# A change to a kernel

A Trainium2 kernel in raw Bass. Each change is traced through the code before it is run; then its result is given, and at the end why.

## The inputs

From the reference program:

~~~python
kernel_name = 'mk_gnn_preln_d1_gnn_r8_af5081'
_drawn_inputs = setup_inputs
def setup_inputs(seed: int=0):
    np.random.seed(seed)
    _w = jnp.asarray
    def _rec_inputs():
        import jax
        import jax.numpy as jnp
        _gk = jax.random.key(seed)
        x = -0.000202 + 1 * jax.random.normal(jax.random.fold_in(_gk, 1), (12500, 128), jnp.float32)
        src = jax.random.randint(jax.random.fold_in(_gk, 2), (200000,), 0, 12500, jnp.int32)
        dst = jax.random.randint(jax.random.fold_in(_gk, 3), (200000,), 0, 12500, jnp.int32)
        _o = jnp.argsort(dst, stable=True)
        src = src[_o]
        dst = dst[_o]
        return (x, src, dst)
    x, src, dst = _rec_inputs()
    def _L0_gnn_setup():
        import jax, jax.numpy as jnp
        import numpy as np
        N, E, F, H, L = (6250, 75000, 128, 128, 5)
        key = jax.random.key(seed)
        ks = jax.random.split(key, 16)
        s = 1.0 / np.sqrt(H)
        u = lambda k, shape: jax.random.uniform(k, shape, jnp.float32, -s, s)
        return {'x': jax.random.normal(ks[0], (N, F), jnp.float32), 'edge_index': jax.random.randint(ks[1], (2, E), 0, N, jnp.int64), 'enc_w1': u(ks[2], (H, F)), 'enc_b1': u(ks[3], (H,)), 'enc_w2': u(ks[4], (H, H)), 'enc_b2': u(ks[5], (H,)), 'conv_w': u(ks[6], (L, H, H)), 'gru_wih': u(ks[7], (3 * H, H)), 'gru_whh': u(ks[8], (3 * H, H)), 'gru_bih': u(ks[9], (3 * H,)), 'gru_bhh': u(ks[10], (3 * H,)), 'dec_w1': u(ks[11], (H, H)), 'dec_b1': u(ks[12], (H,)), 'dec_w2': u(ks[13], (F, H)), 'dec_b2': u(ks[14], (F,))}
    _L0_gnn_all = _L0_gnn_setup()
    _L0_gnn_in = {k: v for k, v in _L0_gnn_all.items() if k in ('enc_w1', 'enc_b1', 'enc_w2', 'enc_b2', 'conv_w', 'gru_wih', 'gru_whh', 'gru_bih', 'gru_bhh', 'dec_w1', 'dec_b1', 'dec_w2', 'dec_b2')}
    del _L0_gnn_all
    return {'x': x, 'src': src, 'dst': dst, 'L0_gnn_enc_w1': _L0_gnn_in['enc_w1'], 'L0_gnn_enc_b1': _L0_gnn_in['enc_b1'], 'L0_gnn_enc_w2': _L0_gnn_in['enc_w2'], 'L0_gnn_enc_b2': _L0_gnn_in['enc_b2'], 'L0_gnn_conv_w': _L0_gnn_in['conv_w'], 'L0_gnn_gru_wih': _L0_gnn_in['gru_wih'], 'L0_gnn_gru_whh': _L0_gnn_in['gru_whh'], 'L0_gnn_gru_bih': _L0_gnn_in['gru_bih'], 'L0_gnn_gru_bhh': _L0_gnn_in['gru_bhh'], 'L0_gnn_dec_w1': _L0_gnn_in['dec_w1'], 'L0_gnn_dec_b1': _L0_gnn_in['dec_b1'], 'L0_gnn_dec_w2': _L0_gnn_in['dec_w2'], 'L0_gnn_dec_b2': _L0_gnn_in['dec_b2']}
def setup_inputs(seed=0):
    import zlib
    import numpy as np
    out = dict(_drawn_inputs(seed))
    spreads = {}
    factors = {'L0_gnn_enc_w1': 3.444,
     'L0_gnn_enc_b1': 5.835,
     'L0_gnn_enc_w2': 3.867,
     'L0_gnn_enc_b2': 9.198,
     'L0_gnn_conv_w': 4.2,
     'L0_gnn_gru_wih': 2.715,
     'L0_gnn_gru_whh': 21.298,
     'L0_gnn_gru_bih': 200.0,
     'L0_gnn_gru_bhh': 200.0,
     'L0_gnn_dec_b1': 8.0,
     'L0_gnn_dec_b2': 4.985}
    for name, (base, spread) in spreads.items():
        noise = np.random.default_rng([zlib.crc32(name.encode()), seed]).standard_normal(out[name].shape)
        drawn = base * np.exp(spread * noise) if base else spread * noise
        out[name] = jnp.asarray(drawn.astype(out[name].dtype))
    for name, factor in factors.items():
        out[name] = (out[name] * factor).astype(out[name].dtype)
    return out
~~~

## The kernel

This version passes the check below. Parts that the changes do not touch are left out, as marked.

~~~python
from contextlib import ExitStack
import concourse.bass as bass
from concourse import mybir
P = 128
F32 = mybir.dt.float32
F32R = mybir.dt.float32r
BF16 = mybir.dt.bfloat16
FP16 = mybir.dt.float16
U8 = mybir.dt.uint8
I16 = mybir.dt.int16
I32 = mybir.dt.int32
ALU = mybir.AluOpType
ACT = mybir.ActivationFunctionType
AX_X = mybir.AxisListType.X
N_NODES = 12500
N_EDGES = 200000
LAYERS = 5
H = 128
EPS = 1e-5
X_PARTS = 4
CHUNK = 512
J = CHUNK // P
CHUNKS = -(-N_NODES // CHUNK)
LAST = CHUNKS - 1
LAST_J = -(-(N_NODES - LAST * CHUNK) // P)
NODES_PAD = LAST * CHUNK + LAST_J * P
BLOCKS = NODES_PAD // P
TILES = -(-N_EDGES // P)
GT = 8
GROUPS = -(-TILES // GT)
GROUP_NODES = NODES_PAD // GROUPS
# ... lines 32 to 37 left out
STEPS = CHUNK // GROUP_NODES
ITER_TILES = STEPS * GT
TAIL_GROUPS = GROUPS - LAST * STEPS
# ... lines 41 to 43 left out
SUM_COLS = CHUNK + MARGIN
DENSE_CHUNKS = 13
PAIRS = LAST - DENSE_CHUNKS
EARLY = 12
FIRST_PAIRS = 6
FIRST_STRIPS = (7, 8, 9, 10, 11, 6)
# ... lines 50 to 57 stand in the diff
PORTION = 2 * PIECE
STRIP_UNITS = PIECES * len(UNITS)
RING_UNITS = 2 * len(UNITS)
SUB = 4
SUBS = DENSE_CHUNKS * CHUNK // SUB
QUARTER = 128
QUARTERS = CHUNK // QUARTER
SET = 4
SET_PAIRS = SET // 2
PAIR_NODES = 2 * SUB
CHUNK_PAIRS = CHUNK // PAIR_NODES
CHUNK_SETS = CHUNK_PAIRS // SET_PAIRS
STEP_SETS = CHUNK_SETS // STEPS
G_LAST = 7
# ... lines 72 to 79 stand in the diff
WIN_ROWS = N_EDGES // GRAIN + 8
FIRST_COLS = -(-TILE_COLS // P)
# ... lines 82 to 100 left out
N_FLAGS = 5
# ... lines 102 to 105 left out
def in_stages(*stages, between=None):
    for number in range(CHUNKS + len(stages) - 1):
        for s in reversed(range(len(stages))):
            chunk = number - s
# ... lines 110 to 116 left out
class Stage:
    def __init__(self, number):
        self.number = number
        self.layer = max(0, number - 1)
        self.building, self.first_strips = number == 0, number == 1
        self.c0 = EARLY if self.building else 0 if self.first_strips else DENSE_CHUNKS
        first = (0, 0) if self.first_strips else (self.c0 - 1, STEPS - 1)
        end = (FIRST_PAIRS, 0) if self.first_strips else (LAST, TAIL_GROUPS - 1)
        self.n_strips = 0 if self.building else FIRST_PAIRS if self.first_strips else DENSE_CHUNKS
        self.groups = [divmod(g, STEPS) for g in range(first[0] * STEPS + first[1], end[0] * STEPS + end[1] + 1)]
# ... lines 127 to 133 left out
        self.group = sum(len(e.groups) for e in earlier) - (first[0] * STEPS + first[1])
        self.half = sum(e.halves for e in earlier) - (2 * first[0] + first[1] // SLOTS)
        self.iteration = sum(e.staged for e in earlier) - first[0]
        self.moved = sum(e.moves for e in earlier)
        self.move0 = self.moved + (1 if self.first_strips else -self.c0)
# ... lines 139 to 166 stand in the diff
        if not isinstance(c, int):
            at = self.c0 + 1
            return c * (2 * 16 * GT) + (self.gathered(at, s) - at * 2 * 16 * GT)
        slot = s % SLOTS
        return 16 * (self.tiles_before[slot] + sum(tiles_of(*g) for g in self.groups if g <= (c, s) and g[1] % SLOTS == slot))
    def strip_chunk(self, i):
        return FIRST_STRIPS[i] if self.first_strips else i
    def number_of(self, chunk):
# ... lines 175 to 181 stand in the diff
            return 2 * FIRST_PORTIONS[min(1, self.layer - 1)][p // 2] + p % 2
        return p
    def unit(self, i, p, u):
        return (i + self.strips) * STRIP_UNITS + (p * len(UNITS) + u)
# ... lines 186 to 189 left out
def gnn(nc, x, src, dst, dst_next, firsts, group_firsts, dst_rows, windows, weights, biases, dec_b2, out):
# ... lines 191 to 201 left out
    with ctx:
# ... lines 203 to 225 left out
        running = sb("running", [P, SUM_COLS])
        chunk_sum = sb("chunk_sum", [P, CHUNK])
        strip_sum = sb("strip_sum", [P, CHUNK])
        h_old = [sb("h_old0", [P, CHUNK]), sb("h_old1", [P, CHUNK])]
# ... lines 230 to 370 left out
        chunk_moved = sem("chunk_moved")
        h_loaded = [sem("h_loaded0"), sem("h_loaded1")]
# ... lines 373 to 422 left out
        def _(sp):
# ... lines 424 to 459 left out
            def load_old(c, j, buffer, last_use):
                if last_use is not None:
                    sp.wait_ge(gru, 5 * last_use + 3)
                    turn(last_use)
                sp.dma_start(h_old[buffer][:, 0:j * P], states[c, :, 0:j * P]).then_inc(h_loaded[buffer], 16)
            def new_state(layer, v, n, c, j):
                if layer < LAYERS - 1:
                    store_state(c, j, gru, 5 * v + 5)
                else:
                    load_x(n, c, j)
            def new_table(layer, v, n, c, j):
                if layer < LAYERS - 1:
                    store_table((layer + 1) % 2, v + CHUNKS, c, j)
                else:
                    store_out(n, c, j)
# ... lines 475 to 477 left out
            def load_piece(k, i, p):
                wait(sp, expanded, (i + k.strips) * STRIP_UNITS + (p - 2) * len(UNITS) + len(UNITS))
                turn(i)
                at = k.piece(i, p) * PIECE * QUARTER
                rows = adjacency.rearrange("(i q) p e -> i p q e", q=4)[k.strip_chunk(i), :, :, at:at + PIECE * QUARTER]
                sp.dma_start(raw[:, p % 2, :, :], rows).then_inc(raw_loaded[p % 2], 16)
            def load_portion(layer, portion, stored):
                sp.wait_ge(table_stored, 16 * (CHUNKS * layer + stored + 1))
                a = portion * PORTION
                sp.dma_start(parts[:, a:a + PORTION, :, :].rearrange("p k i f -> p k (i f)").bitcast(F32),
                             table[layer % 2][a * P:(a + PORTION) * P, :].rearrange("(k p) f -> p k f", p=P)).then_inc(parts_loaded[portion], 16)
            def last_chunk_of(portion):
                return min(LAST, ((portion + 1) * PORTION - 1) // J)
            def building(k):
# ... lines 492 to 510 left out
                for p in range(2):
                    load_piece(Stage(1), 0, p)
                for portion in range(QUARTERS + 1, PORTIONS):
                    load_portion(0, portion, LAST)
            def next_portion(k, portion):
                if k.layer < LAYERS - 1:
# ... lines 517 to 610 stand in the diff
                    wait(sp, gru, 5 * (v - 1) + 3)
                    sp.sem_inc(turns[3], 1)
                    wait(sp, g_turned, v)
                    sp.dma_start(h_old[0][:, 0:j * P], states[c, :, 0:j * P]).then_inc(h_loaded[0], 16)
# ... lines 615 to 617 left out
                for layer in range(LAYERS):
# ... lines 619 to 621 left out
                    sp.wait_ge(g_scattered[layer], 16 * TILES)
                    one_chunk(layer, 0, J)
# ... lines 624 to 630 stand in the diff
            n_consts = [0]
# ... lines 632 to 660 left out
            def gather_half(k, c, half, steps):
                pool.wait_ge(src_staged, c * 2 + (k.half + half + 1))
                pool.sem_inc(turns[0], 1)
                for s in steps:
# ... lines 665 to 667 left out
                    for t in range(tiles_of(c, s)):
                        at = s * GT + t
                        nc.gpsimd.indirect_dma_start(
                            messages[:, slot, t, :, :].rearrange("p i f -> p (i f)").bitcast(F32), None, table[k.layer % 2],
                            bass.IndirectOffsetOnAxis(ap=src_stage[:, at:at + 1], axis=0)).then_inc(gathered[slot], 16)
# ... lines 673 to 682 left out
            def strips(k):
                with pool.Fori(0, FIRST_PAIRS) as c:
                    both_halves(k, c)
                gather_half(k, FIRST_PAIRS, 0, [0])
# ... lines 687 to 714 left out
        def _(act):
# ... lines 716 to 747 left out
            def gates(v, j):
                n = j * P
                act.wait_ge(gates_ps, 4 * v + 1)
                wait(act, gru, 5 * v)
                nc.scalar.activation(gate_r[:, 0:n], r_ps[:, 0:n], ACT.Sigmoid, bias=b_rz[:, R:R + 1]).then_inc(gates_rz, 1)
                act.wait_ge(gates_ps, 4 * v + 2)
                nc.scalar.activation(gate_z[:, 0:n], z_ps[:, 0:n], ACT.Sigmoid, bias=b_rz[:, Z:Z + 1]).then_inc(gates_rz, 1)
# ... lines 755 to 758 left out
            def make_table(v, j, rows=table_ps):
                act.wait_ge(table_sum, v + (CHUNKS + 1))
                act.wait_ge(table_stored, 16 * (v + CHUNKS))
                nc.scalar.activation(by_half[:, 0:j, 0, :], by_tile(rows, j), ACT.Copy).then_inc(table_hi, 1)
# ... lines 763 to 773 left out
            def count_edges(q):
# ... lines 775 to 779 left out
                at = q % Q_PAIRS * PAIR_NODES
# ... lines 781 to 784 left out
            def building(k):
# ... lines 786 to 797 left out
            def expand(k, i, p):
                for u, (a, e) in enumerate(UNITS):
                    unit = k.unit(i, p, u)
                    act.wait_ge(raw_loaded[p % 2], k.pieces_loaded(i, p))
                    wait(act, unit_used, unit - (RING_UNITS - 1))
                    of = raw[:, p % 2, :, a * QUARTER:e * QUARTER].rearrange("p q (k d) -> p k q d", d=QUARTER)
                    to = counts[:, p % 2, a:e, :].rearrange("p k (q d) -> p k q d", d=QUARTER)
                    nc.scalar.activation(to, of, ACT.Copy).then_inc(expanded, 1)
            def strip_done(k, i):
                act.wait_ge(unit_used, (i + k.strips + 1) * STRIP_UNITS)
                nc.scalar.activation(strip_sum[:, :], strip_ps[:, :], ACT.Copy).then_inc(strip_out, 1)
            def chunk_step(layer, t, v, n, j):
# ... lines 810 to 816 left out
                if t == 4:
# ... lines 818 to 860 stand in the diff
                    if p == 0 and i > 0:
                        strip_done(k, i - 1)
                def gru_steps(step):
# ... lines 864 to 882 stand in the diff
                    v = c + layer * CHUNKS
                    gates(v, j)
                    candidate(v, j)
                    if layer < LAYERS - 1:
                        make_table(v, j)
# ... lines 888 to 891 left out
                for layer in range(LAYERS):
                    one_chunk(layer, 0, J)
# ... lines 894 to 900 stand in the diff
            def done(instruction):
# ... lines 902 to 923 left out
            def stats_of(c, j):
                for t in range(j):
                    last = ops.bn_stats(stats[:, bass.ds(c * J + t, 1), :].rearrange("p a s -> p (a s)"),
# ... lines 927 to 941 left out
            ops.scalar_tensor_tensor(out=ln_b, in0=ln_a, scalar=0.25, in1=ln_b, op0=ALU.mult, op1=ALU.add).then_inc(ln_var, 1)
            dve.wait_ge(ln_std, 1)
            done(ops.reciprocal(rstd, ln_b))
            def normalize(c, j):
# ... lines 946 to 951 left out
                last.then_inc(normed, 1)
# ... lines 953 to 1025 left out
            def stage(k, c):
                wait(dve, selected, c * STEPS + k.group)
                ops.tensor_copy(dst_stage[:, :], dst_rel[:, bass.ds(c * ITER_TILES, ITER_TILES)]).then_inc(dst_staged, 1)
                dve.wait_ge(dst_staged, c + (k.iteration + 1))
            def select(k, c, s):
                wait(dve, placed, c * STEPS + (k.group + s - 1))
                n = tiles_of(c, s)
                at = s * GT
                ops.tensor_tensor(selection[:, s % 2, 0:n, :], on_each(cols_ps[s % 2].bitcast(BF16), n),
                                  along(dst_stage[:, at:at + n], ROWS), ALU.is_equal).then_inc(selected, 1)
            def select_next(k, c, s, end):
                if s + 1 < STEPS:
                    if not (isinstance(c, int) and c == LAST and s + 1 >= end):
                        select(k, c, s + 1)
                else:
                    stage(k, c + 1)
                    select(k, c + 1, 0)
            def stage_src(c, half):
                n = SLOTS * GT
                at = half * n
                ops.tensor_copy(src_stage[:, at:at + n], src_all[:, bass.ds(c * ITER_TILES + at, n)]).then_inc(src_staged, 1)
            def combine(k, c, s):
                g = c * STEPS + (k.group + s)
                wait(dve, placed, g)
                ops.tensor_scalar(place[:, :], numbers[:, :], place_cols[:, bass.ds(c * STEPS + s, 1)], None, ALU.is_equal)
                dve.wait_ge(summed, g + 1)
                ops.tensor_reduce(rows[:, :], agg_ps[s % 2][:, 0:2 * H].rearrange("p (i f) -> p f i", i=2), AX_X, ALU.add).then_inc(combined, 1)
                if (s + 1) % SLOTS == 0 and not (isinstance(c, int) and c == LAST):
                    stage_src(c + 1, s // SLOTS)
# ... lines 1055 to 1072 left out
            def add_previous(k, c, s, sum_used):
                if s > 0:
                    add(k, c, s - 1, sum_used)
                else:
                    add(k, c - 1, STEPS - 1)
            def add_first_dense(k, c):
                g = (c - 1) * STEPS + (k.group + STEPS - 1)
                dve.wait_ge(placed, g + 1)
                wait(dve, agg_added, 2 * g)
                ops.tensor_copy(running[:, 0:MARGIN], placed_ps[(STEPS - 1) % 2][:, OLD:WINDOW]).then_inc(agg_added, 2)
            def add_second_dense(k, c):
                g = c * STEPS + k.group
                dve.wait_ge(placed, g + 1)
                wait(dve, agg_added, 2 * g)
                ops.tensor_tensor(running[:, 0:MARGIN], running[:, 0:MARGIN], placed_ps[0][:, MARGIN:OLD], ALU.add).then_inc(agg_added, 1)
                ops.tensor_copy(running[:, MARGIN:MARGIN + GROUP_NODES], placed_ps[0][:, OLD:WINDOW]).then_inc(agg_added, 1)
# ... lines 1089 to 1106 left out
            def after_candidate(layer, v, n, j, h):
# ... lines 1108 to 1123 left out
                ops.tensor_tensor(h_new[:, 0:to], diff[:, 0:to], gate_n[:, 0:to], ALU.add).then_inc(gru, 1)
            def add_bias(n, j):
                dve.wait_ge(dec2_done, n + 1)
                dve.wait_ge(table_stored, 16 * CHUNKS * LAYERS)
                wait(dve, out_stored, 16 * n)
                ops.tensor_tensor(by_tile(out_stage, j), by_tile(dec_ps, j), on_each(b2_all[:, :], j), ALU.add).then_inc(dec_biased, 1)
            def add_x(n, j):
                dve.wait_ge(dec_sig, n + 1)
                dve.wait_ge(x_again, 16 * (n + 1))
                ops.tensor_tensor(out_stage[:, 0:j * P], out_stage[:, 0:j * P], x_stage[:, 0:j * P], ALU.add).then_inc(out_ready, 1)
            def one_hots(m):
# ... lines 1135 to 1139 left out
                last.then_inc(hot, 1)
            def building(k):
# ... lines 1142 to 1153 left out
                for step in range(BUILD_STEPS):
# ... lines 1155 to 1158 left out
                    middle = a + (e - a + 1) // 2
# ... lines 1160 to 1179 left out
            def chunk_step(layer, t, v, n, j, h):
# ... lines 1181 to 1186 left out
                    low_halves(v + CHUNKS, j)
                if t == 5 and last_layer:
# ... lines 1189 to 1256 stand in the diff
                    g = G_STEPS * t
                    if not (isinstance(t, int) and t == 0):
                        dve.wait_ge(g_scattered[layer], 16 * t)
                    elif layer > 0:
# ... lines 1261 to 1267 left out
                    ops.tensor_tensor(tile_messages, tile_halves[:, 0:H], tile_halves[:, H:2 * H], ALU.add).then_inc(g_step[layer], 1)
# ... lines 1269 to 1271 left out
                    ops.tensor_reduce(tile_dup, tile_before, AX_X, ALU.add).then_inc(g_step[layer], 1)
# ... lines 1273 to 1278 left out
                    ops.tensor_tensor(tile_index, tile_row, tile_dst, ALU.add).then_inc(g_step[layer], 1)
                    dve.wait_ge(g_product[layer], 2 * t + 2)
                    ops.tensor_copy(tile_sums, agg_ps[1][:, 0:H]).then_inc(g_step[layer], 1)
                def one_chunk(layer, c, j):
# ... lines 1283 to 1285 left out
                    ops.tensor_copy(chunk_sum[:, 0:n], agg_ps[0][:, 0:n]).then_inc(g_agg, 1)
# ... lines 1287 to 1293 left out
                for layer in range(LAYERS):
# ... lines 1295 to 1298 left out
                        one_tile(layer, t)
                    one_chunk(layer, 0, J)
# ... lines 1301 to 1307 stand in the diff
            pe.wait_ge(consts, N_CONSTS)
            for i in range(FIRST_COLS):
                pe.wait_ge(hot_limits, i + 1)
                for d in range(DENSE_CHUNKS):
                    last = mm(agg_ps[0][:, d:d + 1], before_limit[i % 2][:, d * P:(d + 1) * P], ones_bf[:, :],
                              start=(i == 0 and d == 0), stop=(i == FIRST_COLS - 1 and d == DENSE_CHUNKS - 1), skip_group_check=True)
                last.then_inc(limit_sum, 1)
            pe.wait_ge(loaded, 16 * N_LOADS)
            mm(dec_ps[:, 0:H], ones_all[0:1, :], b2_row, start=True, stop=True).then_inc(b2_sum, 1)
            def rows_of(target, lhs, weight, j):
                for t in range(j):
                    last = mm(target[:, t * H:(t + 1) * H], lhs[:, t * P:(t + 1) * P], weight, start=True, stop=True)
                return last
            def transposes(c, j):
                pe.wait_ge(normed, c + 1)
                wait(pe, xT_ready, c)
                for t in range(j):
                    last = nc.tensor.transpose(tr_ps[:, t * P:(t + 1) * P], x_norm[:, t * H:(t + 1) * H], identity[:, :])
                last.then_inc(transposed, 1)
# ... lines 1327 to 1342 left out
            for i in range(N_FLAGS):
                last = mm(agg_ps[1][0:1, 0:1], flags[:, i:i + 1], ones_all[:, 0:1], start=(i == 0), stop=(i == N_FLAGS - 1))
            last.then_inc(flags_sum, 1)
            for i in range(KEY_BANKS):
# ... lines 1347 to 1352 left out
                last.then_inc(keys_turned, 1)
            def sum_group(k, c, s):
# ... lines 1355 to 1363 left out
                last.then_inc(summed, 1)
            def place_group(k, c, s):
                pe.wait_ge(combined, c * STEPS + (k.group + s + 1))
                mm(placed_ps[s % 2], rows[:, :], place[:, :], start=True, stop=True, skip_group_check=True).then_inc(placed, 1)
# ... lines 1368 to 1378 left out
            def gate_n_input(v, j, a):
                n = j * P
                pe.wait_ge(gates_rz, 2 * v + 1)
                mm(r_ps[:, 0:n], wblock(W_IH + N), a[:, 0:n], start=True, stop=True).then_inc(gates_ps, 1)
# ... lines 1383 to 1397 left out
            def make_table(layer, v, j, rows=table_ps):
                pe.wait_ge(gru, 5 * v + 5)
                pe.wait_ge(table_out, v + CHUNKS)
                rows_of(rows, h_new, wblock(W_CONV + layer + 1), j).then_inc(table_sum, 1)
# ... lines 1402 to 1409 left out
            def build_counts(m):
                pe.wait_ge(hot, m + 1)
                for t in range(SET):
# ... lines 1413 to 1415 left out
                    if t % 2 == 1:
                        last.then_inc(built, 1)
# ... lines 1418 to 1435 left out
            def sum_piece(k, i, p):
                at_first = isinstance(i, int) and i == 0
                for u, (a, e) in enumerate(UNITS):
# ... lines 1439 to 1442 left out
                    if p == 0 and u == 0:
                        wait(pe, strip_out, i + k.strips)
                    pe.wait_ge(expanded, k.unit(i, p, u) + 1)
                    for at in range(a, e):
                        block = k.piece(i, p) * PIECE + at
                        for half in range(2):
                            last = mm(strip_ps, parts[:, block, half, :], counts[:, p % 2, at, :],
                                      start=(p == 0 and at == 0 and half == 0), stop=(p == PIECES - 1 and at == PIECE - 1 and half == 1))
                    last.then_inc(unit_used, 1)
            def chunk_step(k, t, kind, d, v, n):
                last_layer = k.layer == LAYERS - 1
                a = (strip_sum, chunk_sum)[kind]
                if t == 1:
                    complete = ((strip_out, d + (k.strips + 1)), (chunk_moved, d * 2 + 2 * (k.move0 + k.c0 + 1)))[kind]
                    gates(v, J, a, complete, h_old[kind], (h_loaded[kind], k.old_loaded(d, kind)))
                if t == 2:
                    gate_n_input(v, J, a)
                if t == 4:
# ... lines 1461 to 1546 stand in the diff
                    pe.wait_ge(g_step[layer], G_STEPS * t + 2)
                    mm(agg_ps[0][:, 0:P], ones_all[:, :], tile_diag, start=True, stop=True).then_inc(g_product[layer], 1)
                    pe.wait_ge(g_step[layer], G_STEPS * t + 4)
                    mm(agg_ps[1][:, 0:H], tile_equal, tile_messages, start=True, stop=True).then_inc(g_product[layer], 1)
                def one_chunk(layer, c, j):
# ... lines 1552 to 1554 left out
                    for t in range(j):
                        last = nc.tensor.transpose(agg_ps[0][:, t * P:(t + 1) * P], sum_rows[:, t * H:(t + 1) * H], identity[:, :])
                    last.then_inc(g_turned, 1)
# ... lines 1558 to 1564 left out
                for layer in range(LAYERS):
# ... lines 1566 to 1568 left out
                    one_chunk(layer, 0, J)
# ... lines 1570 to 1576 stand in the diff
           L0_gnn_gru_whh, L0_gnn_gru_bih, L0_gnn_gru_bhh, L0_gnn_dec_w1, L0_gnn_dec_b1, L0_gnn_dec_w2, L0_gnn_dec_b2):
# ... lines 1578 to 1580 left out
    def padded(index, filler, n):
# ... lines 1582 to 1617 left out
~~~

## The check

Each version is built for the chip and then run in the instruction-level simulator with its race detector on. The run must end, and the outputs must be finite and agree with the reference within bounds. A version can fail by a data race, a semaphore race, a deadlock, NaN or inf, wrong values, a read of memory that it has not written, or a refusal by the build. The simulator fills memory that was never written with NaN and refuses most reads of bytes that still belong to an earlier tile. The race detector takes semaphore waits and drains, with what follows from them, as order. Queue order serves between TensorE's matmuls and transposes, except in the row-tile case below; on another engine it does not order a compute instruction's write after an earlier compute instruction's read, whatever the distance. It also counts as data races, when nothing orders them, two engines on one PSUM bank and 32-partition quadrant, reads included; two matmuls from different row tiles of one tiling mode into one bank and quadrant; and two Pool instructions in which different Q7 cores both read or both write the same 16 partitions, the cores being counted from each operand's start partition. A wait on an engine's compute instruction covers its earlier compute instructions. Most reads of SBUF or PSUM bytes last written under another tensor's name are refused, padding included.

## Change 1, to the kernel above

~~~diff
--- before.py
+++ after.py
@@ -50,8 +50,8 @@
 PIECE = 7
 PIECES = BLOCKS // PIECE
 UNITS = ((0, 4), (4, 7))
-FIRST_PORTIONS = ((0, 2, 3, 4, 5, 6, 1), (0, 1, 2, 4, 5, 3, 6))
-AHEAD, FRONT = (0, 6), (8, 12)
+FIRST_PORTIONS = ((2, 4, 5, 6, 3, 0, 1), (0, 1, 2, 4, 5, 3, 6))
+AHEAD, FRONT = (10, 6), (12, 12)
 LIGHT = 7
 STEP_PIECES = ((0, 1), (2,), (3, 4), (5, 6), (7, 8), (9,), (10, 11), (12, 13))
 PORTIONS = PIECES // 2
@@ -72,8 +72,6 @@
 SETS = DENSE_CHUNKS * CHUNK_SETS
 BUILD_STEPS = GROUPS - EARLY * STEPS
 HOTS = 3
-LAYER_STEPS = GROUPS - DENSE_CHUNKS * STEPS
-LAYER_PIECES = DENSE_CHUNKS * PIECES
 Q_PAIRS = QUARTER // PAIR_NODES
 KEYS = BLOCKS * SUB
 GRAIN = 16
@@ -139,28 +137,49 @@
         self.strips = sum(e.n_strips for e in earlier)
         self.old = [sum(e.old_loads[i] for e in earlier) for i in range(2)]
         self.tiles_before = [sum(tiles_of(c, s) for e in earlier for c, s in e.groups if s % SLOTS == slot) for slot in range(SLOTS)]
-        if number > 1:
+        self.steps = len(self.groups) - (0 if self.first_strips else 1)
+        self.pieces = self.n_strips * PIECES
+        if number > 0:
             self.spread_gru()
     def pieces_to(self, step):
-        kind, end = min(1, self.layer - 1), LAYER_STEPS - LIGHT
+        front, end = 0 if self.first_strips else FRONT[min(1, self.layer - 1)], self.steps - LIGHT
         if step < end:
-            return FRONT[kind] + -(-(LAYER_PIECES - FRONT[kind]) * (step + 1) // end)
-        return LAYER_PIECES + (0 if self.layer == LAYERS - 1 else min(AHEAD[1], step + 1 - end))
+            return front + -(-(self.pieces - front) * (step + 1) // end)
+        if self.first_strips:
+            return self.pieces + min(AHEAD[0], 2 * (step + 1 - end))
+        return self.pieces + (0 if self.layer == LAYERS - 1 else min(AHEAD[1], step + 1 - end))
     def pieces_at(self, step):
-        before = AHEAD[min(1, self.layer - 1)] if step < 0 else self.pieces_to(step - 1)
+        before = self.pieces_to(step - 1) if step >= 0 else 0 if self.first_strips else AHEAD[min(1, self.layer - 1)]
         return [divmod(m, PIECES) for m in range(before, self.pieces_to(step))]
     def strip_end(self, i):
-        return next(t for t in range(-1, LAYER_STEPS) if self.pieces_to(t) >= (i + 1) * PIECES)
+        return next(t for t in range(-1, self.steps) if self.pieces_to(t) >= (i + 1) * PIECES)
     def spread_gru(self):
-        ready = [(self.strip_end(i) + 2, i) for i in range(DENSE_CHUNKS)]
-        ready += [((d + 1) * STEPS + (2 if d < PAIRS - 1 else 1), DENSE_CHUNKS + d) for d in range(PAIRS)]
+        ready = [(self.strip_end(i) + 2, self.strip_chunk(i)) for i in range(self.n_strips)]
+        if self.first_strips:
+            ready += [(2, LAST)] + [((d + 1) * STEPS + (2 if d < FIRST_PAIRS - 1 else 1), d) for d in range(FIRST_PAIRS)]
+        else:
+            ready += [((d + 1) * STEPS + (2 if d < PAIRS - 1 else 1), DENSE_CHUNKS + d) for d in range(PAIRS)]
+            ready += [(self.steps, LAST)]
         self.gru_at, at = {}, -3
-        for step, chunk in sorted(ready) + [(LAYER_STEPS, LAST)]:
+        for step, chunk in sorted(ready):
             at = self.gru_at[chunk] = max(step, at + 3)
         self.order = sorted(self.gru_at, key=lambda chunk: self.gru_at[chunk])
-        for i in range(DENSE_CHUNKS - 1):
-            assert self.gru_at[i] + 1 <= self.strip_end(i + 1)
-        assert self.gru_at[LAST - 1] + 3 == self.gru_at[LAST] == LAYER_STEPS
+        for i in range(self.n_strips - 1):
+            assert self.gru_at[self.strip_chunk(i)] + 1 <= self.strip_end(i + 1)
+        assert self.gru_at[self.order[-1]] == self.steps
+    def gru_number(self, chunk):
+        return self.v - (1 if self.first_strips else 0) + self.order.index(chunk)
+    def strip_of(self, chunk):
+        return next((i for i in range(self.n_strips) if self.strip_chunk(i) == chunk), None)
+    @property
+    def portions(self):
+        return FIRST_PORTIONS[0 if self.first_strips else 1]
+    def portion_at(self, portion):
+        free = next(t for t in range(self.steps) if self.pieces_to(t) >= (self.n_strips - 1) * PIECES + 2 * portion + 2)
+        chunks = range(portion * PORTION // J, min(LAST, ((portion + 1) * PORTION - 1) // J) + 1)
+        return max([free + 1] + [self.gru_at[c] + 5 for c in chunks if c in self.gru_at and (c != LAST or not self.first_strips)])
+    def buffer_of(self, chunk):
+        return 0 if chunk == LAST or self.strip_of(chunk) is not None else 1
     def active(self, step):
         return [(chunk, step - self.gru_at[chunk] + 1) for chunk in self.order if 1 <= step - self.gru_at[chunk] + 1 <= G_LAST]
     def gathered(self, c, s):
@@ -175,7 +194,7 @@
         if self.layer == 0:
             if chunk >= EARLY:
                 return chunk - EARLY
-            return self.v + (2 * FIRST_STRIPS.index(chunk) if chunk in FIRST_STRIPS else 2 * chunk + 1)
+            return self.gru_number(chunk)
         return self.order.index(chunk)
     def piece(self, i, p):
         if self.number > 1 and isinstance(i, int) and i == 0:
@@ -517,94 +536,46 @@
                     sp.wait_ge(unit_used, (k.strips + k.n_strips - 1) * STRIP_UNITS + (portion + 1) * 2 * len(UNITS))
                     stored = max(k.number_of(c) for c in range(portion * PORTION // J, last_chunk_of(portion) + 1))
                     load_portion(k.layer + 1, portion, stored)
-            def strips(k):
-                c0, n_strips = k.c0, k.n_strips
-                def step_pieces(i, s):
-                    for p in STEP_PIECES[s]:
-                        if p + 2 < PIECES:
-                            load_piece(k, i, p + 2)
-                        elif i < n_strips - 1:
-                            load_piece(k, i + 1, p + 2 - PIECES)
-                        else:
-                            load_piece(Stage(k.number + 1), 0, p + 2 - PIECES)
-                def iteration(i):
-                    v = i * 2 + (k.v - 2)
-                    for s in range(STEPS):
-                        step_pieces(i, s)
-                        if s == 0 and i > 1:
-                            new_state(0, v - 1, None, i + (c0 - 2), J)
-                        if s == 1:
-                            if i > 0:
-                                load_old(i + (c0 - 1), J, 1, v - 1 if i > 1 else None)
-                            if i > 1:
-                                new_table(0, v - 1, None, i + (c0 - 2), J)
-                        if s == 4 and i > 0:
-                            new_state(0, v, None, k.strip_chunk(i - 1), J)
-                            load_old(k.strip_chunk(i), J, 0, v)
-                        if s == 5 and i > 0:
-                            new_table(0, v, None, k.strip_chunk(i - 1), J)
-                        if s == 6 and i == 0:
-                            new_state(0, k.v - 1, None, LAST, LAST_J)
-                            load_old(k.strip_chunk(0), J, 0, k.v - 1)
-                            new_table(0, k.v - 1, None, LAST, LAST_J)
-                        if i == n_strips - 1:
-                            for portion, at in ((0, 3), (2, 5), (3, 7)):
-                                if at == s:
-                                    next_portion(k, portion)
-                for i in range(n_strips):
-                    iteration(i)
-                d = n_strips - 1
-                v = k.v + 2 * d
-                new_state(0, v - 1, None, c0 + d - 1, J)
-                load_old(c0 + d, J, 1, v - 1)
-                new_table(0, v - 1, None, c0 + d - 1, J)
-                next_portion(k, 4)
-                new_state(0, v, None, k.strip_chunk(d), J)
-                new_table(0, v, None, k.strip_chunk(d), J)
-                next_portion(k, 5)
-                next_portion(k, 6)
-                new_state(0, v + 1, None, c0 + d, J)
-                new_table(0, v + 1, None, c0 + d, J)
-                next_portion(k, 1)
             def layers(k):
                 layer, c0 = k.layer, k.c0
                 last_layer = layer == LAYERS - 1
                 following = None if last_layer else Stage(k.number + 1)
                 def load_after(i, p):
                     i, p = divmod(i * PIECES + p + 2, PIECES)
-                    if i < DENSE_CHUNKS:
+                    if i < k.n_strips:
                         load_piece(k, i, p)
                     elif following:
-                        load_piece(following, i - DENSE_CHUNKS, p)
+                        load_piece(following, i - k.n_strips, p)
                 def states_and_tables(step):
                     for chunk, t in k.active(step):
-                        v, n, j = k.v + k.order.index(chunk), k.order.index(chunk), LAST_J if chunk == LAST else J
+                        v, n, j = k.gru_number(chunk), k.order.index(chunk), LAST_J if chunk == LAST else J
+                        strip = k.strip_of(chunk)
                         if t == 4:
                             new_state(layer, v, n, chunk, j)
-                            if chunk < DENSE_CHUNKS - 1:
-                                load_old(chunk + 1, J, 0, v)
-                            if chunk == DENSE_CHUNKS - 1:
+                            if chunk == LAST and k.first_strips:
+                                load_old(k.strip_chunk(0), J, 0, v)
+                            elif strip is not None and strip + 1 < k.n_strips:
+                                load_old(k.strip_chunk(strip + 1), J, 0, v)
+                            elif strip is not None and not k.first_strips:
                                 load_old(LAST, LAST_J, 0, v)
-                            if DENSE_CHUNKS <= chunk < LAST - 1:
+                            elif strip is None and chunk + 1 < (FIRST_PAIRS if k.first_strips else LAST):
                                 load_old(chunk + 1, J, 1, v)
                         if t == (7 if last_layer else 5):
                             new_table(layer, v, n, chunk, j)
-                load_old(0, J, 0, k.v - 1)
+                if not k.first_strips:
+                    load_old(0, J, 0, k.v - 1)
                 for i, p in k.pieces_at(-1):
                     load_after(i, p)
-                for step in range(LAYER_STEPS + G_LAST):
-                    if step < LAYER_STEPS:
+                for step in range(k.steps + G_LAST):
+                    if step < k.steps:
                         for i, p in k.pieces_at(step):
                             load_after(i, p)
                     if step == 1:
-                        load_old(c0, J, 1, k.v - 1)
+                        load_old(c0, J, 1, None if k.first_strips else k.v - 1)
                     states_and_tables(step)
-                    for portion in (0, 1, 2, 4, 5):
-                        if k.pieces_to(step - 2) < (DENSE_CHUNKS - 1) * PIECES + 2 * portion + 2 <= k.pieces_to(step - 1):
+                    for portion in k.portions:
+                        if k.portion_at(portion) == step:
                             next_portion(k, portion)
-                    if step == k.gru_at[DENSE_CHUNKS - 1] + 5:
-                        next_portion(k, 3)
-                next_portion(k, 6)
             def general():
                 def one_chunk(layer, c, j):
                     v = c + layer * CHUNKS
@@ -624,7 +595,7 @@
                     with sp.Fori(1, LAST) as c:
                         one_chunk(layer, c, J)
                     one_chunk(layer, LAST, LAST_J)
-            choose(sp, general, building, strips, layers)
+            choose(sp, general, building, layers, layers)
             sp.wait_ge(out_stored, 16 * CHUNKS)
         @block.gpsimd
         def _(pool):
@@ -818,43 +789,11 @@
                     (relu_first(n, j) if last_layer else make_table(v, j))
                 if t == 6 and last_layer:
                     sigmoid_out(n, j)
-            def strips(k):
-                def middle(i, s, v):
-                    if s == 0 and i > 0:
-                        strip_done(k, i - 1)
-                    if i == 0 and 2 <= s <= 5:
-                        chunk_step(0, s - 1, k.v - 1, None, LAST_J)
-                    if i > 1 and s < 3:
-                        chunk_step(0, s + 4, v - 1, None, J)
-                    if i > 0 and s != 3 and 1 <= s <= 6:
-                        chunk_step(0, s, v, None, J)
-                    if i > 0 and s in (5, 6):
-                        chunk_step(0, s - 4, v + 1, None, J)
-                for i in range(k.n_strips):
-                    v = i * 2 + (k.v - 2)
-                    for s in range(STEPS):
-                        pieces = STEP_PIECES[s]
-                        for p in pieces[:-1]:
-                            expand(k, i, p)
-                        if len(pieces) > 1:
-                            middle(i, s, v)
-                        expand(k, i, pieces[-1])
-                        if len(pieces) == 1:
-                            middle(i, s, v)
-                strip_done(k, k.n_strips - 1)
-                v = k.v + 2 * (k.n_strips - 1)
-                chunk_step(0, 4, v - 1, None, J)
-                chunk_step(0, 1, v, None, J)
-                chunk_step(0, 2, v, None, J)
-                chunk_step(0, 1, v + 1, None, J)
-                chunk_step(0, 4, v, None, J)
-                chunk_step(0, 2, v + 1, None, J)
-                chunk_step(0, 4, v + 1, None, J)
             def layers(k):
                 layer = k.layer
                 following = None if layer == LAYERS - 1 else Stage(k.number + 1)
                 def widen(i, p):
-                    if i < DENSE_CHUNKS:
+                    if i < k.n_strips:
                         expand(k, i, p)
                     else:
                         expand(following, 0, p)
@@ -864,19 +803,19 @@
                     active = k.active(step)
                     for chunk, t in active:
                         if t != 3:
-                            chunk_step(layer, t, k.v + k.order.index(chunk), k.order.index(chunk), LAST_J if chunk == LAST else J)
+                            chunk_step(layer, t, k.gru_number(chunk), k.order.index(chunk), LAST_J if chunk == LAST else J)
                     for chunk, t in active:
                         if t == 3:
-                            chunk_step(layer, t, k.v + k.order.index(chunk), k.order.index(chunk), LAST_J if chunk == LAST else J)
+                            chunk_step(layer, t, k.gru_number(chunk), k.order.index(chunk), LAST_J if chunk == LAST else J)
                 for i, p in k.pieces_at(-1):
                     widen(i, p)
-                for step in range(LAYER_STEPS):
+                for step in range(k.steps):
                     for i, p in k.pieces_at(step):
                         widen(i, p)
-                    if not following and step == LAYER_STEPS - LIGHT:
+                    if not following and step == k.steps - LIGHT:
                         strip_done(k, DENSE_CHUNKS - 1)
                     gru_steps(step)
-                for step in range(LAYER_STEPS, LAYER_STEPS + G_LAST):
+                for step in range(k.steps, k.steps + G_LAST):
                     gru_steps(step)
             def general():
                 def one_chunk(layer, c, j):
@@ -894,7 +833,7 @@
                     with act.Fori(1, LAST) as c:
                         one_chunk(layer, c, J)
                     one_chunk(layer, LAST, LAST_J)
-            choose(act, general, building, strips, layers)
+            choose(act, general, building, layers, layers)
         @block.vector
         def _(dve):
             n_prep = [0]
@@ -1189,68 +1128,47 @@
                     add_bias(n, j)
                 if t == 6 and last_layer:
                     add_x(n, j)
-            def strips(k):
-                def iteration(i):
-                    v = i * 2 + (k.v - 2)
-                    for s in range(STEPS):
-                        select_next(k, i, s, STEPS)
-                        if s == 1 and i == 0:
-                            add_restart(k, k.v - 2)
-                        elif s > 0 or i > 0:
-                            add_previous(k, i, s, sum_used=k.v - 1 if i < 2 else v - 1)
-                        combine(k, i, s)
-                        if i == 0 and 2 <= s <= 5:
-                            chunk_step(0, s - 1, k.v - 1, None, LAST_J, h_old[0])
-                        if i > 1 and s < 3:
-                            chunk_step(0, s + 4, v - 1, None, J, h_old[1])
-                        if i > 0 and s < 7:
-                            chunk_step(0, s, v, None, J, h_old[0])
-                        if i > 0 and s > 4:
-                            chunk_step(0, s - 4, v + 1, None, J, h_old[1])
-                stage_src(0, 0)
-                stage_src(0, 1)
-                stage(k, 0)
-                select(k, 0, 0)
-                for i in range(FIRST_PAIRS):
-                    iteration(i)
-                v = k.v + 2 * (FIRST_PAIRS - 1)
-                add_previous(k, FIRST_PAIRS, 0, sum_used=None)
-                combine(k, FIRST_PAIRS, 0)
-                add(k, FIRST_PAIRS, 0, sum_used=v - 1)
-                chunk_step(0, 4, v - 1, None, J, h_old[1])
-                for t in (2, 3, 4):
-                    chunk_step(0, t, v, None, J, h_old[0])
-                for t in (2, 3, 4):
-                    chunk_step(0, t, v + 1, None, J, h_old[1])
             def layers(k):
                 layer, c0 = k.layer, k.c0
                 def gru_steps(step):
                     for chunk, t in k.active(step):
-                        h = h_old[0 if chunk < DENSE_CHUNKS or chunk == LAST else 1]
-                        chunk_step(layer, t, k.v + k.order.index(chunk), k.order.index(chunk), LAST_J if chunk == LAST else J, h)
-                stage_src(c0 - 1, 1)
-                stage_src(c0, 0)
-                stage(k, c0 - 1)
-                select(k, c0 - 1, STEPS - 1)
-                select_next(k, c0 - 1, STEPS - 1, STEPS)
-                combine(k, c0 - 1, STEPS - 1)
-                for step in range(LAYER_STEPS):
+                        chunk_step(layer, t, k.gru_number(chunk), k.order.index(chunk), LAST_J if chunk == LAST else J, h_old[k.buffer_of(chunk)])
+                if k.first_strips:
+                    stage_src(0, 0)
+                    stage_src(0, 1)
+                    stage(k, 0)
+                    select(k, 0, 0)
+                else:
+                    stage_src(c0 - 1, 1)
+                    stage_src(c0, 0)
+                    stage(k, c0 - 1)
+                    select(k, c0 - 1, STEPS - 1)
+                    select_next(k, c0 - 1, STEPS - 1, STEPS)
+                    combine(k, c0 - 1, STEPS - 1)
+                for step in range(k.steps):
                     c, s = c0 + step // STEPS, step % STEPS
-                    select_next(k, c, s, TAIL_GROUPS)
+                    last = step == k.steps - 1
+                    sum_used = k.gru_number(c - 2) if c > c0 + 1 else k.v - 1
+                    if not (last and k.first_strips):
+                        select_next(k, c, s, TAIL_GROUPS)
                     if step == 0:
-                        add_first_dense(k, c)
+                        if not k.first_strips:
+                            add_first_dense(k, c)
                     elif step == 1:
-                        add_second_dense(k, c)
+                        if k.first_strips:
+                            add_restart(k, k.v - 2)
+                        else:
+                            add_second_dense(k, c)
                     else:
-                        add_previous(k, c, s, sum_used=k.v + k.order.index(c - 2) if c > c0 + 1 else k.v - 1)
-                    if step < LAYER_STEPS - 1:
+                        add_previous(k, c, s, sum_used=sum_used)
+                    if last:
+                        gru_steps(step)
+                        combine(k, c, s)
+                        add(k, c, s, sum_used=sum_used)
+                    else:
                         combine(k, c, s)
                         gru_steps(step)
-                    else:
-                        gru_steps(step)
-                        combine(k, c, s)
-                        add(k, c, s)
-                for step in range(LAYER_STEPS, LAYER_STEPS + G_LAST):
+                for step in range(k.steps, k.steps + G_LAST):
                     gru_steps(step)
             def general():
                 def one_tile(layer, t):
@@ -1301,7 +1219,7 @@
                     with dve.Fori(1, LAST) as c:
                         one_chunk(layer, c, J)
                     one_chunk(layer, LAST, LAST_J)
-            choose(dve, general, building, strips, layers)
+            choose(dve, general, building, layers, layers)
         @block.tensor
         def _(pe):
             mm = nc.tensor.matmul
@@ -1461,86 +1379,54 @@
                     (decode_first(n, J) if last_layer else make_table(k.layer, v, J))
                 if t == 5 and last_layer:
                     decode_second(n, J)
-            def strips(k):
-                def last_chunk_step(t, v):
-                    if t == 1:
-                        gates(v, LAST_J, chunk_sum, (chunk_moved, 2 * k.move0), h_old[0], (h_loaded[0], 16 * k.old[0]))
-                    if t == 2:
-                        gate_n_input(v, LAST_J, chunk_sum)
-                    if t == 4:
-                        make_table(0, v, LAST_J)
-                for i in range(FIRST_PAIRS):
-                    v = i * 2 + (k.v - 2)
-                    for s in range(STEPS):
-                        if i == 0 and s == 0:
-                            for p in STEP_PIECES[s]:
-                                sum_piece(k, i, p)
-                        sum_group(k, i, s)
-                        if i == 0:
-                            last_chunk_step(s - 1, k.v - 1)
-                        if i > 1 and s < 3:
-                            chunk_step(k, s + 4, 1, i - 2, v - 1, None)
-                        if i > 0 and s < 7:
-                            chunk_step(k, s, 0, i - 1, v, None)
-                        if i > 0 and s > 4:
-                            chunk_step(k, s - 4, 1, i - 1, v + 1, None)
-                        if i > 0 or s > 0:
-                            for p in STEP_PIECES[s]:
-                                sum_piece(k, i, p)
-                        place_group(k, i, s)
-                d = FIRST_PAIRS - 1
-                v = k.v + 2 * d
-                sum_group(k, FIRST_PAIRS, 0)
-                place_group(k, FIRST_PAIRS, 0)
-                chunk_step(k, 4, 1, d - 1, v - 1, None)
-                chunk_step(k, 1, 0, d, v, None)
-                chunk_step(k, 2, 0, d, v, None)
-                chunk_step(k, 1, 1, d, v + 1, None)
-                chunk_step(k, 4, 0, d, v, None)
-                chunk_step(k, 2, 1, d, v + 1, None)
-                chunk_step(k, 4, 1, d, v + 1, None)
             def layers(k):
                 layer, c0 = k.layer, k.c0
                 last_layer = layer == LAYERS - 1
                 following = None if last_layer else Stage(k.number + 1)
                 def sum_pieces(pieces):
                     for i, p in pieces:
-                        if i < DENSE_CHUNKS:
+                        if i < k.n_strips:
                             sum_piece(k, i, p)
                         else:
                             sum_piece(following, 0, p)
                 def last_chunk_step(t, v, n):
-                    if t == 1:
+                    if t == 1 and k.first_strips:
+                        gates(v, LAST_J, chunk_sum, (chunk_moved, 2 * k.move0), h_old[0], (h_loaded[0], 16 * k.old[0]))
+                    elif t == 1:
                         gates(v, LAST_J, running, (agg_added, 2 * (k.group + GROUPS)), h_old[0], (h_loaded[0], k.old_loaded(DENSE_CHUNKS, 0)))
                     if t == 2:
-                        gate_n_input(v, LAST_J, running)
+                        gate_n_input(v, LAST_J, chunk_sum if k.first_strips else running)
                     if t == 4:
                         (decode_first(n, LAST_J) if last_layer else make_table(layer, v, LAST_J))
                     if t == 5 and last_layer:
                         decode_second(n, LAST_J)
                 def gru_steps(step):
                     for chunk, t in k.active(step):
-                        n = k.order.index(chunk)
+                        n, v, strip = k.order.index(chunk), k.gru_number(chunk), k.strip_of(chunk)
                         if chunk == LAST:
-                            last_chunk_step(t, k.v + n, n)
-                        elif chunk < DENSE_CHUNKS:
-                            chunk_step(k, t, 0, chunk, k.v + n, n)
+                            last_chunk_step(t, v, n)
+                        elif strip is not None:
+                            chunk_step(k, t, 0, strip, v, n)
                         else:
-                            chunk_step(k, t, 1, chunk - DENSE_CHUNKS, k.v + n, n)
+                            chunk_step(k, t, 1, chunk - c0, v, n)
                 sum_pieces(k.pieces_at(-1))
-                sum_group(k, c0 - 1, STEPS - 1)
-                for step in range(LAYER_STEPS):
+                if not k.first_strips:
+                    sum_group(k, c0 - 1, STEPS - 1)
+                for step in range(k.steps):
                     c, s = c0 + step // STEPS, step % STEPS
+                    if step == k.steps - 1:
+                        gru_steps(step)
                     sum_group(k, c, s)
-                    if step == 0:
+                    if step == 0 and not k.first_strips:
                         place_group(k, c0 - 1, STEPS - 1)
-                    if step == LAYER_STEPS - 1:
+                    if step == k.steps - 1:
                         place_group(k, c, s)
-                    gru_steps(step)
+                    else:
+                        gru_steps(step)
                     sum_pieces(k.pieces_at(step))
-                    if step < LAYER_STEPS - 1:
+                    if step < k.steps - 1:
                         place_group(k, c, s)
-                for step in range(LAYER_STEPS, LAYER_STEPS + G_LAST):
+                for step in range(k.steps, k.steps + G_LAST):
                     gru_steps(step)
             def general():
                 def one_tile(layer, t):
@@ -1570,7 +1456,7 @@
                     with pe.Fori(1, LAST) as c:
                         one_chunk(layer, c, J)
                     one_chunk(layer, LAST, LAST_J)
-            choose(pe, general, building, strips, layers)
+            choose(pe, general, building, layers, layers)
 BUILD_ROOM = (PORTIONS - 2) * PORTION * 2 * H
 ROOM = (BLOCKS * 2 * H + 2 * PIECE * CHUNK + 2 * PIECE * CHUNK // 4 + SLOTS * GT * 2 * H + 2 * GT * ROWS)
 def kernel(x, src, dst, L0_gnn_enc_w1, L0_gnn_enc_b1, L0_gnn_enc_w2, L0_gnn_enc_b2, L0_gnn_conv_w, L0_gnn_gru_wih,
~~~

### Trace

1. Hunks in order.
 - Constants: `FIRST_PORTIONS[0]` becomes (2,4,5,6,3,0,1), `AHEAD` (10,6), `FRONT` (12,12); `LAYER_STEPS` and `LAYER_PIECES` go.
 - `Stage`: `steps`, `pieces`, `spread_gru` also for stage 1, `gru_number`, `strip_of`, `portions`, `portion_at`, `buffer_of`; `number_of` for layer 0.
 - SP: `strips` removed; `layers` serves stage 1 (`raw`, `parts`, `h_old`, `states`, `table`).
 - ACT: `strips` removed; `widen` bounds (`counts`, `strip_sum`).
 - DVE: `strips` removed; restart, selection and add branches (`chunk_sum`, `running`).
 - PE: `strips` removed; gate operands chosen by stage, and the order of the last step changed (`agg_ps`, `placed_ps`, `strip_ps`).
 - The four changed `choose` calls (SP, ACT, DVE, PE) pass `layers` twice.

2. Sizes. CHUNKS=25, LAST=24, LAST_J=2, BLOCKS=98, GROUPS=196, STEPS=8, TAIL_GROUPS=4, PIECES=14, PORTIONS=7. Stage 1 has groups (0,0) to (6,0), 49, so steps=49 and pieces=84. Stage 2 has groups 103 to 195, 93, so steps=92, which equals the removed 196-104; pieces=182.

3. Do the asserts hold for stage 1? `end`=42, and `pieces_to(t)`=2(t+1). Strip ends are 6,13,20,27,34,41. `gru_at`: 24:2, 7:8, 0:11, 8:15, 1:18, 9:22, 2:26, 10:29, 3:34, 11:37, 4:42, 6:45, 5:49. Strip assertions: 9≤13, 16≤20, 23≤27, 30≤34, 38≤41. The last is 49 = steps. They hold.

4. Do they hold for stage 2? `pieces_to(t)`=14+2t and strip i ends at 7i. `gru_at` for strips 0 to 12 is 2,9,16,23,30,37,45,53,58,65,72,79,86; the closest assertion is 54≤56 for i=7. Pairs 13 to 23: 12,19,26,34,42,50,61,68,75,82,89. LAST is 92. Later stages have the same FRONT and the same plan. Spacing is at least 3 everywhere. They hold.

5. Does the numbering of `gru` shift? The order is 24,7,0,8,1,9,2,10,3,11,4,6,5. `self.v - 1 + index` gives 24: v-1, 7: v, 0: v+1, up to 6: v+10, 5: v+11. The old formula gives the same values. Semaphore thresholds built on these numbers stay.

6. Piece loads. Stage 1 has `pieces_at(-1)` empty, and `building` loads pieces 0 and 1. At step 0 SP loads 2 and 3, at step 20 it loads 42 and 43, at step 46 it loads 94 and 95. Stage 2 starts at 10: `pieces_at(-1)` is 10, 11, loading 12 and 13. No piece is skipped or doubled. Each load waits `expanded` through the piece two earlier, so its `raw` half is free.

7. Are `parts` portions ready in the new order? `portion_at` in stage 1 gives 2:38, 0:39, 4:40, 5:41, 6:42, 3:42, 1:54. PE takes stage-2 strip 0 portions 2,4,5,6,3 at steps 42 to 46. Portion 3 needs chunks 10 to 13; chunk 11 has gru 37 and its table at step 41, before 42. Portion 1 needs chunk 5, table at step 53, loaded at 54, inside the loop end of 56. PE takes portion 0 at stage 2's step -1 and portion 1 at its step 0. Stage 1 goes through `FIRST_PORTIONS[0]` and stage 2's `piece` reads index `min(1, 0)`=0, the same tuple; the loads come in the order 2, 0, 4, 5, 6, 3, 1, each before its use.

8. Is the old portion still being read? `next_portion` waits `unit_used` for the last strip in natural order, and strip 5 of stage 1 takes natural order. Portion 6 at step 42 needs the 84th piece, which PE does at step 41. In stage 2 portion 3 goes at 91 and portion 6 at 97; the loop runs through 98. All portions are issued.

9. Can `table_stored` be met by a later store? At step 38 chunk 3's store (v+7) is issued before portion 2 waits for v+6. The Trainium skill's DMA page warns that two DMAs in flight on one semaphore make an intermediate count ambiguous. ACT's `make_table` waits `16 * (v + CHUNKS)` before filling `by_half`, so store v+7 starts only after v+6 has landed. This closes it.

10. `h_old[1]` is loaded at step 1 with `last_use` None, where the old code did it at step 9. Could a building use remain? Only v=12 (LAST) is still to come, and it reads `h_old[0]`. Stores of v≤11 through `new_state` wait gru 5v+5, later than the 5v+3 that frees the buffer; the building lines that issue them are left out, but the removed stage-1 code began at k.v-1. `h_old[0]` is loaded for chunk 7 at LAST's t=4 with last use v-1, then passed from strip to strip. Strip 5 loads nothing further, giving six loads per buffer, as before.

11. `strip_sum` reuse. ACT's `strip_done(i)` waits for all units of strip i. PE's t=2 read for strip i-1 is at `gru_at`+1, at or before `strip_end(i)`, and `gru_steps` precedes `sum_pieces`. For i=5: read at 38, units end at 41. The transition piece (i=6, p=0) triggers `strip_done(k, 5)` at step 42, and PE's first stage-2 piece waits for it. `RING_UNITS` of 4 lets ACT expand p=0 first. No cycle.

12. `chunk_sum`. Restart stays at step 1; LAST gates at step 2 wait `2 * k.move0`. For c≥2 `sum_used` is gru_number(c-2)=v+2c-3, the old value. Chunk 4 is read by step 43, and the move of chunk 5 is at step 48. Stage 2's final add now carries `sum_used`=gru_number(22), whose gates are at 82 and 83; even if waited on, it is long met.

13. Last step of stage 1, step 48. Active are chunk 4 with t=7 and chunk 6 with t=4. PE now runs `make_table` before `sum_group`; it waits gru 5v+5, which DVE produces in `gru_steps(47)`, while `low_halves` in DVE's `gru_steps(48)`, before `combine`, needs that table. DVE's earlier `add_previous` needs only group 47's placement, already issued by PE. PE then sums, DVE combines, PE places, DVE adds, and PE gates chunk 5 at 49. Were PE's steps after `place_group`, DVE and PE would wait on each other; the new order avoids that. In stage 2, step 91 has t=3 and t=6, for which PE has no work.

14. Staging. In stage 1 `stage_src` runs twice, then follows `combine` through (5,7), staging both halves of chunk 6; skipping `select_next` on step 48 matches the removed tail. Counts for Pool are unchanged.

15. The riskiest new access is the early refill of `parts` with ten pieces of stage 2 consumed before stage 1 ends. It is closed by the `unit_used` and `table_stored` waits in `next_portion`, with every load placed before its use on SP. The unseen parts_loaded wait and building's buffer uses leave some doubt. No printed line leads to a failure; the forecast is a pass.

Verdict before the run: it passes the check (chance of passing: 80 in 100).

### Result

The version passed the check.

## Why change 1 passed

A near version deadlocked:

~~~text
DeadlockException: Deadlock detected!
simulate(): machine quiescent with 41 timeline(s) still parked — deadlock:
  core 0 I-21946: parked on SemWait { wait: SyncWait { sync_type: semaphore, id: 147, ant_name: Some("placed"), wait_mode: sem_ge_imm, wait_value: Some(143), wait_reg: None }, receive_overhead_ns: 7 }
  core 0 I-35903: parked on SemWait { wait: SyncWait { sync_type: semaphore, id: 168, ant_name: Some("expanded"), wait_mode: sem_ge_imm, wait_value: Some(165), wait_reg: None }, receive_overhead_ns: 29 }
~~~

From that version to this one (the hunks that bear on the fault; 2 others are left out):

~~~diff
--- before.py
+++ after.py
@@ -51,5 +51,5 @@
 PIECES = BLOCKS // PIECE
 UNITS = ((0, 4), (4, 7))
-FIRST_PORTIONS = ((2, 3, 4, 5, 6, 0, 1), (0, 1, 2, 4, 5, 3, 6))
+FIRST_PORTIONS = ((2, 4, 5, 6, 3, 0, 1), (0, 1, 2, 4, 5, 3, 6))
 AHEAD, FRONT = (10, 6), (12, 12)
 LIGHT = 7
@@ -172,4 +172,11 @@
     def strip_of(self, chunk):
         return next((i for i in range(self.n_strips) if self.strip_chunk(i) == chunk), None)
+    @property
+    def portions(self):
+        return FIRST_PORTIONS[0 if self.first_strips else 1]
+    def portion_at(self, portion):
+        free = next(t for t in range(self.steps) if self.pieces_to(t) >= (self.n_strips - 1) * PIECES + 2 * portion + 2)
+        chunks = range(portion * PORTION // J, min(LAST, ((portion + 1) * PORTION - 1) // J) + 1)
+        return max([free + 1] + [self.gru_at[c] + 5 for c in chunks if c in self.gru_at and (c != LAST or not self.first_strips)])
     def buffer_of(self, chunk):
         return 0 if chunk == LAST or self.strip_of(chunk) is not None else 1
@@ -567,10 +574,7 @@
                         load_old(c0, J, 1, None if k.first_strips else k.v - 1)
                     states_and_tables(step)
-                    for portion in (2, 3, 4, 5, 6) if k.first_strips else (0, 1, 2, 4, 5):
-                        if k.pieces_to(step - 2) < (k.n_strips - 1) * PIECES + 2 * portion + 2 <= k.pieces_to(step - 1):
+                    for portion in k.portions:
+                        if k.portion_at(portion) == step:
                             next_portion(k, portion)
-                    if step == (k.steps - LIGHT + 2 if k.first_strips else k.gru_at[DENSE_CHUNKS - 1] + 5):
-                        next_portion(k, 0 if k.first_strips else 3)
-                next_portion(k, 1 if k.first_strips else 6)
             def general():
                 def one_chunk(layer, c, j):
~~~

The easiest place to break is the refill of `parts` for the next layer. SP issues both the table stores and the portion loads, in program order, and a load first waits on `table_stored`. A load placed before a store it needs stops SP for good.

Portion 3 needs chunks 10 to 13. In stage 1 chunk 11 has `gru_at` 37, so its `new_table` comes at step 41. `portion_at` takes the maximum of `free + 1` = 39 and `self.gru_at[c] + 5` = 42, and `states_and_tables(step)` runs first.

The near version looked only at freed pieces: 76 < 78 <= 78 put portion 3 at step 39. Its message fits. Step 39 still loads pieces 80 and 81, but piece 82 is loaded at step 40. PE's `expanded` wait of 165 is unit 164 = 5*28 + 24: strip 5, p = 12, piece 82. `placed` 143 is group 101 + 41, step 41, whose `place_group` follows those pieces; DVE's first wait for it in the printed order is `select`'s, called by `select_next` at step 42 before the add, so the waiter is likely that one. SP's own wait is not among the two lines shown.

The order (2, 4, 5, 6, 3, 0, 1) lets PE take portion 3 last of the five early portions, at step 46. The rule comes from the code: a wait on an in-order queue must not precede the instruction there that satisfies it.

On a chip. No chip run of this version is shown, and a pass in the simulator leaves that open.

The trace in hindsight. The forecast was right. Step 7 decided it: chunk 11's table at step 41, portion 3 at 42, use at step 46, portion 1 at 54. Step 13's claim that the other order would make DVE and PE wait on each other rests on left-out DVE lines around `low_halves`; neither message line shows it, and that order alone was not run. Step 10 also leaned on left-out building code. The pass settles for the simulator the doubts step 15 left, the unseen `parts_loaded` wait and building's buffer uses.

To carry over. When a schedule of refills is merged or reordered, check for each load both that its buffer is free and that every store it waits for is issued earlier on the same queue, using the latest chunk the load covers.
